# A change to a kernel

A Trainium2 kernel in raw Bass. Each change is traced through the code before it is run; then its result is given, and at the end why.

## The inputs

From the reference program:

~~~python
kernel_name = 'mk_metaformer_d4_conv_nhwc256_r2_9624d7'
~~~

The reference program's inputs, by name, type and shape:

~~~text
x: float32 [8, 32, 32, 128]
L0_conv_w1: float32 [128, 16]
L0_conv_b1: float32 [16]
L0_conv_w2: float32 [16, 128]
L0_conv_b2: float32 [128]
L0_conv_gamma: float32 [128]
L0_conv_beta: float32 [128]
L0_conv_moving_mean: float32 [128]
L0_conv_moving_var: float32 [128]
L0_ffn_gate_w: float32 [128, 8]
L0_ffn_gate_b: float32 [8]
L0_ffn_w1: float32 [8, 128, 512]
L0_ffn_b1: float32 [8, 512]
L0_ffn_w2: float32 [8, 512, 128]
L0_ffn_b2: float32 [8, 128]
L1_conv_W1: float32 [128, 32]
L1_conv_b1: float32 [32]
L1_conv_W2: float32 [32, 72]
L1_conv_b2: float32 [72]
L1_ffn_Wg: float32 [128, 8]
L1_ffn_bg: float32 [8]
L1_ffn_W1: float32 [8, 128, 512]
L1_ffn_b1: float32 [8, 512]
L1_ffn_W2: float32 [8, 512, 128]
L1_ffn_b2: float32 [8, 128]
L2_conv_base_weight: float32 [128, 128]
L2_conv_spline_weight: float32 [128, 128, 9]
L2_conv_spline_scaler: float32 [128, 128]
L2_conv_bn_base_gamma: float32 [128]
L2_conv_bn_base_beta: float32 [128]
L2_conv_bn_base_mean: float32 [128]
L2_conv_bn_base_var: float32 [128]
L2_conv_bn_spline_gamma: float32 [128]
L2_conv_bn_spline_beta: float32 [128]
L2_conv_bn_spline_mean: float32 [128]
L2_conv_bn_spline_var: float32 [128]
L2_ffn_gate_w: float32 [128, 8]
L2_ffn_gate_b: float32 [8]
L2_ffn_W1: float32 [8, 128, 256]
L2_ffn_b1: float32 [8, 256]
L2_ffn_W2: float32 [8, 256, 128]
L2_ffn_b2: float32 [8, 128]
L3_conv_W: float32 [128, 128]
L3_ffn_gate_w: float32 [128, 16]
L3_ffn_gate_b: float32 [16]
L3_ffn_w1: float32 [16, 128, 256]
L3_ffn_w2: float32 [16, 128, 256]
L3_ffn_w3: float32 [16, 256, 128]
~~~

## The kernel

This version passes the check below. Parts that the changes do not touch are left out, as marked.

~~~python
from contextlib import ExitStack
import numpy as np
import concourse.bass as bass
from concourse import mybir
ALU = mybir.AluOpType
ACT = mybir.ActivationFunctionType
AX = mybir.AxisListType
F32 = mybir.dt.float32
BF16 = mybir.dt.bfloat16
I32 = mybir.dt.int32
P = 128
C = 128
B, HH, WW = 8, 32, 32
IMG = HH * WW
N = B * IMG
NT = N // P
TPB = IMG // P
BANK = 512
# ... lines 19 to 32 left out
        self.base = 0
class Chain:
    def __init__(self, eng, sem, before):
        self.eng, self.sem, self.before, self.n = eng, sem, before, 0
    def note(self, ins):
        self.n += 1
        ins.then_inc(self.sem.h, 1)
    def settle(self):
        self.eng.wait_ge(self.sem.h, self.before + self.n)
    def link(self, ins):
        self.note(ins)
        self.settle()
def past(i, k):
    return not isinstance(i, int) or i >= k
# ... lines 47 to 63 left out
def spelled_out(n, unroll, body):
    for i in range(n):
        body(i, i % unroll)
class Core:
    def __init__(self, nc, ctx, ins, out):
        self.nc, self.ctx, self.ins, self.out = nc, ctx, ins, out
        self.sems = {}
        def sb(name, shape, dt=F32):
            return ctx.enter_context(nc.sbuf_tensor(name, shape, dt))
        self.sb = sb
        self.x = sb("residual", [P, NT, C])
        self.ch = sb("channel_major", [P, B * 34 * 34])
        self.rows0 = sb("rows_first_choice", [P, NT, ROW])
        self.rows1 = sb("rows_second_choice", [P, NT, ROW])
        self.wts = sb("expert_weights", [P, 12288])
        self.ps = ctx.enter_context(nc.psum_tensor("psum", [P, 8, BANK], F32))
        self.xn = self.flat(self.rows0)[:, 0:N].rearrange("p (t c) -> p t c", c=C)
        self.mixed = self.flat(self.rows1)[:, 0:N]
        self.ident = sb("identity", [P, P])
# ... lines 83 to 93 left out
        self.eps3, self.eps5, self.eps6, self.eps7 = (self.eps[:, j:j + 1] for j in range(4))
# ... lines 95 to 104 left out
    def flat(t):
        return t[:].rearrange("p t c -> p (t c)")
    def sem(self, name):
        if name not in self.sems:
            self.sems[name] = Sem(self.ctx.enter_context(self.nc.semaphore(name)))
        return self.sems[name]
    def advance(self, **counts):
        for name, n in counts.items():
            self.sems[name].base += n
def constants(k):
    nc = k.nc
    s_set = k.sem("const_set")
    s_made = k.sem("const_made")
    s_x = k.sem("x_loaded")
    x_dram = k.ins["x"].rearrange("b h w c -> (b h w) c").rearrange("(t p) c -> p t c", p=P)
    with ExitStack() as ctx, nc.Block() as block:
# ... lines 121 to 134 left out
        def _(dve):
            dve.memset(k.ident[:], 0.0).then_inc(s_set.h, 1)
# ... lines 137 to 148 left out
        def _(pool):
            pool.wait_ge(s_set.h, 4)
            pool.affine_select(out=k.ident[:], in_=k.ident[:], compare_op=ALU.not_equal, fill=1.0, base=0,
# ... lines 152 to 160 left out
            pool.iota(k.token_id[:], pattern=[[2 * P, NT], [1, 2]], base=0, channel_multiplier=2).then_inc(s_made.h, 1)
            pool.iota(k.token_id1[:], pattern=[[P, NT]], base=0, channel_multiplier=1)
    k.advance(const_set=5, const_made=8, x_loaded=16 * (B + 2))
STAT_OPS = 6
def finish_stats(dve, k, ch, tiles=slice(0, NT)):
    mean, var4, spare = k.mean[:, tiles], k.var4[:, tiles], k.rstd[:, tiles]
    def col(j):
        return k.stats[:, tiles, j]
    ch.note(dve.tensor_tensor(mean, col(1), col(4), ALU.add))
    ch.note(dve.tensor_tensor(var4, col(1), col(4), ALU.subtract))
    ch.note(dve.tensor_tensor(spare, col(2), col(5), ALU.add))
    ch.settle()
    ch.note(dve.tensor_scalar(mean, mean, 0.5, None, ALU.mult))
    ch.link(dve.tensor_tensor(var4, var4, var4, ALU.mult))
    ch.link(dve.scalar_tensor_tensor(out=var4, in0=spare, scalar=4.0 / C, in1=var4, op0=ALU.mult, op1=ALU.add))
# ... lines 176 to 185 stand in the diff
    def when(name, n):
# ... lines 187 to 207 stand in the diff
            for b in range(B):
                ch = Chain(dve, s["norm_step"], s["norm_step"].base + b * per)
                tiles = slice(b * TPB, (b + 1) * TPB)
# ... lines 211 to 219 stand in the diff
            ch.settle()
            finish_stats(dve, k, ch)
            dve.wait_ge(*when("root_ready", 1))
            dve.reciprocal(k.rstd[:], k.rstd[:]).then_inc(s["rstd_ready"].h, 1)
            dve.wait_ge(*when("rstd_ready", 1))
            dve.scalar_tensor_tensor(out=k.var4[:], in0=k.mean[:], scalar=-1.0, in1=k.rstd[:], op0=ALU.mult,
                                     op1=ALU.mult).then_inc(s["rstd_ready"].h, 1)
# ... lines 227 to 241 stand in the diff
                    bank, at = 2 * (b % 2) + t // 4, (t % 4) * P
                    ins = pe.transpose(k.ps[:, bank, at:at + P], k.xn[:, b * TPB + t, :], k.ident[:])
                ins.then_inc(s["turned"].h, 1)
        @block.scalar
        def _(act):
            act.wait_ge(*when("norm_step", B * per + STAT_OPS))
            act.activation(k.rstd[:], k.var4[:], ACT.Sqrt, bias=k.eps6, scale=0.25).then_inc(s["root_ready"].h, 1)
            act.wait_ge(*when("rstd_ready", 2))
# ... lines 250 to 259 stand in the diff
                if padded:
                    ins = act.activation(ch4[:, b, 1:33, 1:33], turned.rearrange("p a (h w) -> p (a h) w", w=WW), ACT.Copy)
                else:
                    ins = act.activation(k.ch[:, b * IMG:(b + 1) * IMG], turned.rearrange("p a n -> p (a n)"), ACT.Copy)
                ins.then_inc(s["turned_copied"].h, 1)
            normalise(0)
            for b in range(B):
# ... lines 267 to 276 stand in the diff
        k.advance(border_cleared=1)
def ffn_inputs(k, layer):
    i = k.ins
    if layer == 0:
        return i["L0_ffn_gate_w"], i["L0_ffn_gate_b"], i["L0_ffn_w1"], i["L0_ffn_b1"], i["L0_ffn_w2"], i["L0_ffn_b2"]
    if layer == 1:
        return i["L1_ffn_Wg"], i["L1_ffn_bg"], i["L1_ffn_W1"], i["L1_ffn_b1"], i["L1_ffn_W2"], i["L1_ffn_b2"]
    if layer == 2:
        return i["L2_ffn_gate_w"], i["L2_ffn_gate_b"], i["L2_ffn_W1"], i["L2_ffn_b1"], i["L2_ffn_W2"], i["L2_ffn_b2"]
    return i["L3_ffn_gate_w"], i["L3_ffn_gate_b"], i["L3_ffn_w1"], i["L3_ffn_w2"], i["L3_ffn_w3"], None
ROUTE_STATS = 1 + TPB + STAT_OPS
class Router:
    BANK_A, BANK_B = 6, 7
    def __init__(self, k, layer, ctx, mixed, mixed_ready, room=None):
        nc, f = k.nc, FFN[layer]
        self.k, self.nc, self.layer, self.f = k, nc, layer, f
        self.mixed, self.mixed_ready = mixed, mixed_ready
        self.E, self.K = E, K = f["E"], f["K"]
        self.T = N * K // P + E
# ... lines 296 to 301 left out
        self.s = {n: k.sem(n) for n in names}
        taken = 0
        def sb(name, shape, dt=F32):
            nonlocal taken
            size = int(np.prod(shape[1:]))
            if room is None or dt == BF16 or taken + size > room.shape[1]:
                return ctx.enter_context(nc.sbuf_tensor(f"{name}_{layer}", shape, dt))[:]
            view = room[:, taken:taken + size]
            taken += size
            view = view if dt == F32 else view.bitcast(dt)
            if len(shape) == 2:
                return view
            letters = "abc"[:len(shape) - 1]
            return view.rearrange(f"p ({' '.join(letters)}) -> p {' '.join(letters)}",
                                  **{x: n for x, n in zip(letters, shape[1:])})
        self.gw = sb("gate_w", [P, E])
        self.gb = sb("gate_b", [P, E])
        self.turned = sb("turned_rows", [P, IMG])
# ... lines 320 to 335 left out
        self.ntf = sb("tiles", [P, 3, E])
        self.plan = self.turned[:, 0:3 * 144].rearrange("p (a n) -> p a n", a=3)
        self.rows = [k.rows0, k.rows1]
    def when(self, name, n):
        return self.s[name].h, self.s[name].base + n
# ... lines 341 to 349 left out
    def load_weights(self, sp):
        for dst, src in expert_weight_loads(self.k, self.layer):
            sp.dma_start(dst, src).then_inc(self.s["weights_loaded"].h, 16)
    def turn_back(self, pe, b):
        sem, n = self.mixed_ready(b)
        pe.wait_ge(sem.h, n)
# ... lines 356 to 358 left out
        for t in range(TPB):
            bank, at = (self.BANK_A, self.BANK_B)[t // 4], (t % 4) * P
            ins = pe.transpose(self.k.ps[:, bank, at:at + P], mixed[:, t * P:(t + 1) * P], self.k.ident[:])
        ins.then_inc(self.s["mix_turned"].h, 1)
    def turn_rows(self, pe, b):
        pe.wait_ge(*self.when("rows_ready", b + 1))
        for t in range(TPB):
            bank, at = (self.BANK_A, self.BANK_B)[t // 4], (t % 4) * P
# ... lines 367 to 387 left out
    def reset(self, dve):
        dve.memset(self.k.counts[:], 0.0).then_inc(self.s["route_reset"].h, 1)
        dve.memset(self.msk[:], 0.0).then_inc(self.s["route_reset"].h, 1)
        dve.wait_ge(*self.when("route_reset", 2))
    def add(self, dve, b):
        k, tiles = self.k, slice(b * TPB, (b + 1) * TPB)
        ch = Chain(dve, self.s["add_step"], self.s["add_step"].base + b * ROUTE_STATS)
        dve.wait_ge(*self.when("mix_turned", b + 1))
        xs = k.x[:, tiles, :].rearrange("p t c -> p (t c)")
        both = k.ps[:, self.BANK_A:self.BANK_B + 1, :].rearrange("p a n -> p (a n)")
# ... lines 398 to 403 left out
    def norm(self, dve, b):
        k, tiles = self.k, slice(b * TPB, (b + 1) * TPB)
        dve.wait_ge(*self.when("route_root", b + 1))
        dve.reciprocal(k.rstd[:, tiles], k.rstd[:, tiles]).then_inc(self.s["route_rstd"].h, 1)
# ... lines 408 to 412 left out
        for c in range(self.K):
            src = k.token_id1[:, tiles] if self.K == 1 else k.token_id[:, tiles, c]
# ... lines 415 to 418 left out
        ch = Chain(dve, self.s["choose_step"], self.s["choose_step"].base + b * self.choose_ops)
# ... lines 420 to 442 left out
    def place(self, dve, b):
        k, E, K, f = self.k, self.E, self.K, self.f
        oh, pos, tmp, exo, wsum = self.oh, self.pos, self.tmp, self.exo, self.wsum
        tiles = slice(b * TPB, (b + 1) * TPB)
        ch = Chain(dve, self.s["place_step"], self.s["place_step"].base + b * self.place_ops)
# ... lines 448 to 470 left out
        dve.tensor_copy(k.rows0[:, tiles, C + 1], w0).then_inc(self.s["slots_ready"].h, 1)
        if K == 2:
            dve.tensor_tensor(k.rows1[:, tiles, C + 1], w0, exo[:, :, E], ALU.mult).then_inc(self.s["slots_ready"].h, 1)
# ... lines 474 to 476 left out
        ch = Chain(dve, self.s["plan_step"], self.s["plan_step"].base)
# ... lines 478 to 502 left out
    def root(self, act, b):
        k, tiles = self.k, slice(b * TPB, (b + 1) * TPB)
        act.wait_ge(*self.when("add_step", (b + 1) * ROUTE_STATS))
        act.activation(k.rstd[:, tiles], k.var4[:, tiles], ACT.Sqrt, bias=k.eps5,
                       scale=0.25).then_inc(self.s["route_root"].h, 1)
    def keep_rows(self, act, b):
        k, tiles = self.k, slice(b * TPB, (b + 1) * TPB)
# ... lines 510 to 521 left out
    def send(self, pool, b):
        K = self.K
# ... lines 524 to 563 left out
    def done(self):
        E, K = self.E, self.K
        self.k.advance(mix_turned=B, add_step=B * ROUTE_STATS, route_root=B, route_rstd=B, rows_ready=B, rows_turned=B,
                       rows_kept=B, rows_copied=B if K == 2 else 0, gate_loaded=32, logits_ready=B,
                       choose_step=B * self.choose_ops, chosen=B, exp_ready=B, ranked=B,
                       place_step=B * self.place_ops, slots_ready=K * B, rows_sent=16 * (NT * K + E), pads_ready=1,
                       plan_step=self.plan_ops, route_reset=2)
# ... lines 571 to 594 left out
def experts(k, layer):
    nc, f = k.nc, FFN[layer]
    E, K, F = f["E"], f["K"], f["F"]
    T = N * K // P + E
    J = F // P
# ... lines 600 to 605 left out
    s = {n: k.sem(n) for n in names}
    s_row = [k.sem(f"slot_rows{r}") for r in range(RING)]
    s_out = [k.sem(f"results_sent{r}") for r in range(RING)]
# ... lines 609 to 612 left out
    def when(name, n):
        return s[name].h, s[name].base + n
    with ExitStack() as ctx, nc.Block() as block:
        def sb(name, shape, dt=F32):
            return ctx.enter_context(nc.sbuf_tensor(f"{name}_{layer}", shape, dt))
# ... lines 618 to 634 left out
        def _(sp):
# ... lines 636 to 642 left out
            def load(t, u):
# ... lines 644 to 646 left out
                sp.dma_start(rt[:, u, :], k.dispatched[bass.ds(row, P), :]).then_inc(s_row[u].h, 16)
            steps(sp, T, RING, load)
        @block.tensor
        def _(pe):
            if b2 is not None:
                pe.wait_ge(*when("bias_loaded", 16 * 5))
                pe.transpose(k.ps[:, PSY, 0:E * J], brows[:], k.ident[0:E * J, 0:E * J]).then_inc(s["bias_turned"].h, 1)
                pe.wait_ge(*when("bias_kept", 1))
            pe.wait_ge(k.sem("weights_loaded").h, k.sem("weights_loaded").base + loads)
            def turn_rows(t, u):
                pe.wait_ge(s_row[u].h, s_row[u].base + (t - u) * (16 // RING) + 16)
                pe.transpose(k.ps[:, PSX + u % 2, 0:P], rt[:, u, 0:C], k.ident[:]).then_inc(s["x_turned"].h, 1)
# ... lines 659 to 688 left out
        def _(act):
            if b2 is not None:
                act.wait_ge(*when("bias_turned", 1))
                act.activation(bcol[:], k.ps[:, PSY, 0:E * J], ACT.Copy).then_inc(s["bias_kept"].h, 1)
                act.wait_ge(*when("bias_kept", 1))
            act.wait_ge(k.sem("weights_loaded").h, k.sem("weights_loaded").base + loads)
            def copy_weights(t, u):
# ... lines 696 to 698 left out
                act.activation(wc[:, u % 2, :], first[:, bass.ds(e, 1), :].rearrange("p a f -> p (a f)"),
                               ACT.Copy).then_inc(s["w_copied"].h, 1)
            def activate(t, u):
# ... lines 702 to 711 left out
                for j in range(J):
                    cols = slice(j * P, (j + 1) * P)
                    ins = act.activation(hs[:, u % HB, cols], k.ps[:, PSH + u % 2, cols], f["act"],
                                         bias=bcol[:, bass.ds(e * J + j, 1)])
# ... lines 716 to 723 left out
        def _(dve):
# ... lines 725 to 742 left out
            def scale(t, u):
# ... lines 744 to 774 left out
        def _(pool):
            last = pool.to_reg(N * K - 1)
            def send(t, u):
                pool.wait_ge(*when("y_scaled", t + 1))
                pool.indirect_dma_start(
                    out=k.returned[0:N * K, :],
                    out_offset=bass.IndirectOffsetOnAxis(ap=rt[:, u, C:C + 1].bitcast(I32), axis=0),
                    in_=ys[:, u, :], in_offset=None, bounds_check=last, oob_is_err=False).then_inc(s_out[u].h, 16)
            spelled_out(T, RING, send)
            for u in range(RING):
                pool.wait_ge(s_out[u].h, s_out[u].base + 16 * uses[u])
    k.advance(x_turned=T, x_copied=T, w_copied=T, hidden_ready=T, act_ready=T,
              y_ready=T, y_scaled=T, weights_loaded=loads)
    if gated:
        k.advance(gated_ready=T)
    if f["guard"]:
        k.advance(guard_step=7 * T)
    if b2 is not None:
        k.advance(bias_split=5, bias_loaded=16 * 5, bias_turned=1, bias_kept=1)
    for r in range(RING):
        s_row[r].base += 16 * uses[r]
        s_out[r].base += 16 * uses[r]
def load_columns(sp, sem, dst, vectors):
    for j, v in enumerate(vectors):
        sp.dma_start(dst[:, j:j + 1], v.rearrange("(c a) -> c a", a=1)).then_inc(sem.h, 16)
# ... lines 800 to 808 stand in the diff
    SIDE = 47
    slope_scale = 0.1 / LN2
    norm_scale = slope_scale * float(np.sqrt(5.0) * LN2)
    xch = k.ch[:, 0:N].rearrange("p (b n) -> p b n", b=B)
    slope = k.flat(k.rows0).rearrange("p (b n) -> p b n", b=B)[:, :, 0:IMG]
    energy = k.mixed.rearrange("p (b n) -> p b n", b=B)
    with ExitStack() as ctx, nc.Block() as block:
        def sb(name, shape, dt=F32):
            return ctx.enter_context(nc.sbuf_tensor(name, shape, dt))
        w = k.wts[:]
        pad = w[:, 0:SIDE * SIDE].rearrange("p (h w) -> p h w", w=SIDE)
        tmp = w[:, 2210:2210 + 47 * 46]
        s2 = w[:, 4372:4372 + 46 * 46].rearrange("p (h w) -> p h w", w=46)
        s4 = w[:, 6488:6488 + 44 * 44].rearrange("p (h w) -> p h w", w=44)
# ... lines 823 to 829 stand in the diff
        b1 = sb("squeeze_b", [RED, 1])
        rng = sb("range", [P, 2, B])
        rngall = sb("range_all", [P, 2, B])
        inv = sb("range_inverse", [P, B])
        lowest = sb("lowest", [P, B])
        sums = sb("slope_sums", [P, B])
        sq = sb("squeezed", [P, B])
        hid = sb("squeeze_hidden", [RED, B])
        exc = sb("excite", [P, B])
        gain = sb("gain", [P, B])
        bn = sb("bn_scale", [P, 4])
        route = Router(k, 0, ctx, lambda b: energy[:, b, :], lambda b: (s["mix_used"], s["mix_used"].base + b + 1),
                       room=w[:, 8192:10024])
        @block.sync
        def _(sp):
            load_columns(sp, s["mix_loaded"], vec, [i["L0_conv_b2"], i["L0_conv_gamma"], i["L0_conv_beta"],
                                                    i["L0_conv_moving_mean"], i["L0_conv_moving_var"]])
            sp.dma_start(w1[:], i["L0_conv_w1"]).then_inc(s["mix_loaded"].h, 16)
# ... lines 848 to 860 stand in the diff
            dve.tensor_scalar(rng[:, 1, :], rng[:, 1, :], -1.0, None, ALU.mult).then_inc(s["mix_range"].h, 1)
            dve.wait_ge(*when("mix_allmax", 1))
            ch.link(dve.tensor_tensor(inv[:], rngall[:, 0, :], rngall[:, 1, :], ALU.add))
# ... lines 864 to 898 stand in the diff
            ch.link(dve.tensor_tensor(bn[:, 2:3], bn[:, 1:2], vec[:, 3:4], ALU.mult))
            ch.link(dve.tensor_tensor(bn[:, 2:3], vec[:, 2:3], bn[:, 2:3], ALU.subtract))
# ... lines 901 to 973 stand in the diff
            act.activation(hid[:], k.ps[0:RED, 0, 0:B], ACT.Relu, bias=b1[:]).then_inc(s["mix_excite"].h, 1)
            act.wait_ge(*when("mix_mm", 2))
# ... lines 976 to 1001 stand in the diff
            for b in range(B - 1):
                route.turn_back(pe, b)
                route.turn_rows(pe, b)
                route.gate(pe, b)
                route.rank(pe, b)
            route.finish_tensor(pe)
    route.done()
def mixer_involution(k):
    nc, i = k.nc, k.ins
    RED = i["L1_conv_W1"].shape[1]
    TAPS = 9
    GROUPS = i["L1_conv_W2"].shape[1] // TAPS
    GC = C // GROUPS
    PER = 2 * TAPS
    names = ("inv_loaded", "inv_prep", "inv_bias", "inv_ones", "inv_hidden", "inv_biased", "inv_kernel", "inv_product",
             "inv_sum", "inv_stored")
    s = {n: k.sem(n) for n in names}
    loads = 16 * (4 * 2 + 2)
    def when(name, n):
        return s[name].h, s[name].base + n
    ch4 = k.ch[:].rearrange("p (b h w) -> p b h w", b=B, h=34)
    with ExitStack() as ctx, nc.Block() as block:
        def sb(name, shape, dt=F32):
            return ctx.enter_context(nc.sbuf_tensor(name, shape, dt))
        tail = slice(7 * TPB * ROW, 7 * TPB * ROW + 2 * BANK)
        hid = k.flat(k.rows0)[:, tail].rearrange("p (a n) -> p a n", a=2)
# ... lines 1028 to 1037 left out
        route = Router(k, 1, ctx, mixed, lambda b: (s["inv_stored"], s["inv_stored"].base + 2 * (b + 1)))
# ... lines 1039 to 1045 left out
        def _(sp):
            for g in range(4):
                rows = slice(RED * g, RED * (g + 1))
                sp.dma_start(w2[rows, :], i["L1_conv_W2"]).then_inc(s["inv_loaded"].h, 16)
                sp.dma_start(b1[rows, :], i["L1_conv_b1"].rearrange("(c a) -> c a", a=1)).then_inc(s["inv_loaded"].h, 16)
# ... lines 1051 to 1068 left out
        def _(pe):
# ... lines 1070 to 1076 left out
            def hidden(b, half):
                if 2 * b + half:
                    pe.wait_ge(*when("inv_biased", 2 * b + half))
                pe.matmul(k.ps[:, 0, :].rearrange("p (h w) -> p h w", w=WW), w1r[:].rearrange("p a r -> p (a r)"),
                          window(b, half, 1, 1), start=True, stop=True).then_inc(s["inv_hidden"].h, 1)
            def kernel_entries(b, n):
                half, tap = n // TAPS, n % TAPS
                if tap == 0:
                    pe.wait_ge(*when("inv_biased", 2 * b + half + 1))
                if b * PER + n >= 3:
                    pe.wait_ge(*when("inv_product", b * PER + n - 2))
                rows = slice(RED * (tap % 4), RED * (tap % 4 + 1))
                pe.matmul(k.ps[:, 1 + n % 3, :], w2x[rows, tap * P:(tap + 1) * P], hid[rows, half, :],
                          start=True, stop=True).then_inc(s["inv_kernel"].h, 1)
            def add_up(b, n):
                half, tap = n // TAPS, n % TAPS
                if tap == 0 and b:
                    pe.wait_ge(*when("inv_stored", 2 * b + half - 1))
# ... lines 1095 to 1112 left out
        def _(act):
            act.wait_ge(*when("inv_loaded", loads))
            def bias(b, half):
                act.wait_ge(*when("inv_hidden", 2 * b + half + 1))
                if b:
                    act.wait_ge(*when("inv_kernel", (b - 1) * PER + (half + 1) * TAPS))
                act.activation(hid[:, half, :], k.ps[:, 0, :], ACT.Identity, bias=b1[:]).then_inc(s["inv_biased"].h, 1)
            def store(b, half):
                act.wait_ge(*when("inv_sum", b * PER + (half + 1) * TAPS))
                act.activation(mixed(b)[:, half * BANK:(half + 1) * BANK], k.ps[:, 4 + half, :],
                               ACT.Copy).then_inc(s["inv_stored"].h, 1)
# ... lines 1124 to 1138 left out
        def _(dve):
# ... lines 1140 to 1151 left out
            for b in range(B):
                for n in range(PER):
                    half, tap = n // TAPS, n % TAPS
# ... lines 1155 to 1157 left out
                    dve.scalar_tensor_tensor(
                        out=prods[n % 3].rearrange("p (h w) -> p h w", w=WW),
                        in0=k.ps[:, 1 + n % 3, :].rearrange("p (h w) -> p h w", w=WW), scalar=b2[:, tap:tap + 1],
                        in1=window(b, half, tap // 3, tap % 3), op0=ALU.add, op1=ALU.mult).then_inc(s["inv_product"].h, 1)
# ... lines 1162 to 1164 left out
def mixer_spline(k):
# ... lines 1166 to 1171 left out
    s = {n: k.sem(n) for n in names}
    def when(name, n):
        return s[name].h, s[name].base + n
    with ExitStack() as ctx, nc.Block() as block:
        def sb(name, shape, dt=F32):
            return ctx.enter_context(nc.sbuf_tensor(name, shape, dt))
# ... lines 1178 to 1182 left out
        bn = sb("spline_bn", [P, 2, 4])
# ... lines 1184 to 1188 left out
        route = Router(k, 2, ctx, lambda b: k.ch[:, b * IMG:(b + 1) * IMG],
                       lambda b: (s["spl_bn"], s["spl_bn"].base + 2 * (b + 1)))
# ... lines 1191 to 1204 left out
        def _(dve):
# ... lines 1206 to 1226 left out
            def to_unit_range(c, u):
                if c >= 2:
                    dve.wait_ge(*when("spl_abs", KN * (c - 1)))
                dve.tensor_scalar(xu[:, u, :], k.ch[:, c * BANK:(c + 1) * BANK], rng[:, 0:1], rng[:, 2:3],
                                  ALU.subtract, ALU.mult).then_inc(s["spl_v"].h, 1)
# ... lines 1232 to 1255 left out
        def _(act):
# ... lines 1257 to 1263 left out
            def base(c, u):
# ... lines 1265 to 1267 left out
                act.activation(silu[:, u, :], k.ps[:, u, :], ACT.Silu, scale=bn[:, 0, 1:2],
                               bias=bn[:, 0, 2:3]).then_inc(s["spl_silu"].h, 1)
# ... lines 1270 to 1305 left out
def mixer_attention(k):
# ... lines 1307 to 1310 left out
    def when(name, n):
        return s[name].h, s[name].base + n
    xft = k.ch[:, 0:N]
    with ExitStack() as ctx, nc.Block() as block:
        def sb(name, shape, dt=F32):
            return ctx.enter_context(nc.sbuf_tensor(name, shape, dt))
# ... lines 1317 to 1319 left out
        def mixed(b):
            at = (b - 1) * IMG if b else N
            return k.ch[:, at:at + IMG]
        route = Router(k, 3, ctx, mixed, lambda b: (s["att_out"], s["att_out"].base + 2 * (b + 1)))
# ... lines 1324 to 1373 left out
        def _(dve):
            def norms(b):
                for t in range(b * TPB + 1, (b + 1) * TPB, 2):
                    ins = dve.scalar_tensor_tensor(out=r2_tiles[:, t // 2 % 8, :], in0=k.xn[:, t, :], scalar=1.0,
                                                   in1=k.xn[:, t, :], op0=ALU.mult, op1=ALU.mult,
                                                   accum_out=ssq[:, t:t + 1])
# ... lines 1380 to 1394 left out
            def squares(b, u):
                for h in range(2):
                    for j in range(KEYS):
                        n = h * KEYS + j
                        dve.wait_ge(*when("att_relu", b * 2 * KEYS + n + 1))
                        if past(b, 1) or n >= 2:
                            dve.wait_ge(*when("att_y", b * 2 * KEYS + n - 1))
                        dve.tensor_tensor(r2[:, n % 2, :], rel[:, n % 2, :], rel[:, n % 2, :],
                                          ALU.mult).then_inc(s["att_square"].h, 1)
                        route.vector_between(dve, b, n, 2 * KEYS)
                    dve.wait_ge(*when("att_y", b * 2 * KEYS + (h + 1) * KEYS))
                    dve.tensor_copy(mixed(b)[:, h * BANK:(h + 1) * BANK], k.ps[:, 4 + h, :]).then_inc(s["att_out"].h, 1)
# ... lines 1407 to 1410 left out
        def _(pe):
            pe.wait_ge(*when("att_loaded", 16))
            def values(b, u):
                if past(b, 2):
                    pe.wait_ge(*when("att_copied", b - 1))
                for t in range(TPB):
                    bank, at = 4 + 2 * u + t // 4, (t % 4) * P
# ... lines 1418 to 1421 left out
                for t in range(TPB):
                    bank, at = 2 * u + t // 4, (t % 4) * P
# ... lines 1424 to 1455 left out
    src = k.returned[:].rearrange("(t p k) c -> p t (k c)", p=P, k=2)
# ... lines 1457 to 1477 left out
def build(nc, ins, out, upto=99):
# ... lines 1479 to 1482 left out
        for layer in range(4):
# ... lines 1484 to 1502 left out
    arrays, ins = {}, {}
# ... lines 1504 to 1506 left out
        ins[name] = nc.dram_tensor(f"in_{name}", a.shape, F32, kind="ExternalInput").ap()
# ... lines 1508 to 1511 left out
~~~

## The check

Each version is built for the chip and then run in the instruction-level simulator with its race detector on. The run must end, and the outputs must be finite and agree with the reference within bounds. A version can fail by a data race, a semaphore race, a deadlock, NaN or inf, wrong values, a read of memory that it has not written, or a refusal by the build. The simulator fills memory that was never written with NaN and refuses most reads of bytes that still belong to an earlier tile. The race detector takes semaphore waits and drains, with what follows from them, as order. Queue order serves between TensorE's matmuls and transposes, except in the row-tile case below; on another engine it does not order a compute instruction's write after an earlier compute instruction's read, whatever the distance. It also counts as data races, when nothing orders them, two engines on one PSUM bank and 32-partition quadrant, reads included; two matmuls from different row tiles of one tiling mode into one bank and quadrant; and two Pool instructions in which different Q7 cores both read or both write the same 16 partitions, the cores being counted from each operand's start partition. A wait on an engine's compute instruction covers its earlier compute instructions. Most reads of SBUF or PSUM bytes last written under another tensor's name are refused, padding included.

## Change 1, to the kernel above

~~~diff
--- before.py
+++ after.py
@@ -176,10 +176,10 @@
 def norm_mixer(k, layer):
     nc = k.nc
     choices = FFN[layer - 1]["K"] if layer else 0
-    names = ("rows_back0", "rows_back1", "choices_added", "norm_step", "root_ready", "rstd_ready", "norm_even", "norm_odd",
+    names = ("choices_added", "norm_step", "root_ready", "rstd_ready", "norm_most", "norm_rest",
              "turned", "turned_copied", "border_cleared")
     s = {n: k.sem(n) for n in names}
-    s_back = [s["rows_back0"], s["rows_back1"]]
+    s_back = [k.sem(f"rows_back{b}") for b in range(B)]
     padded = layer == 1
     per = min(choices, 1) + TPB
     ch4 = k.ch[:].rearrange("p (b h w) -> p b h w", b=B, h=34)
@@ -187,21 +187,21 @@
         return s[name].h, s[name].base + n
     with ExitStack() as ctx, nc.Block() as block:
         if choices:
-            back = ctx.enter_context(nc.sbuf_tensor(f"back_{layer}", [P, 2, TPB, choices * C], F32))
+            size = TPB * choices * C
+            rooms = [k.wts[:, j * size:(j + 1) * size] for j in range(B - 2)]
+            rooms += [k.flat(k.rows1)[:, j * size:(j + 1) * size] for j in range(2)]
+            back = [r.rearrange("p (t c) -> p t c", t=TPB) for r in rooms]
             src = k.returned[0:N * choices, :].rearrange("(t p k) c -> p t (k c)", p=P, k=choices)
             @block.sync
             def _(sp):
                 for b in range(B):
-                    if b >= 2:
-                        sp.wait_ge(*when("norm_step", (b - 2) * per + 1))
-                    sp.dma_start(back[:, b % 2], src[:, b * TPB:(b + 1) * TPB, :]).then_inc(s_back[b % 2].h, 16)
+                    sp.dma_start(back[b], src[:, b * TPB:(b + 1) * TPB, :]).then_inc(s_back[b].h, 16)
         if choices == 2:
             @block.gpsimd
             def _(pool):
                 for b in range(B):
-                    pool.wait_ge(s_back[b % 2].h, s_back[b % 2].base + 16 * (b // 2 + 1))
-                    rows = back[:, b % 2]
-                    pool.tensor_tensor(rows[:, :, 0:C], rows[:, :, 0:C], rows[:, :, C:2 * C],
+                    pool.wait_ge(s_back[b].h, s_back[b].base + 16)
+                    pool.tensor_tensor(back[b][:, :, 0:C], back[b][:, :, 0:C], back[b][:, :, C:2 * C],
                                        ALU.add).then_inc(s["choices_added"].h, 1)
         @block.vector
         def _(dve):
@@ -211,9 +211,9 @@
                 if choices == 2:
                     dve.wait_ge(*when("choices_added", b + 1))
                 elif choices:
-                    dve.wait_ge(s_back[b % 2].h, s_back[b % 2].base + 16 * (b // 2 + 1))
+                    dve.wait_ge(s_back[b].h, s_back[b].base + 16)
                 if choices:
-                    ch.link(dve.tensor_tensor(k.x[:, tiles, :], k.x[:, tiles, :], back[:, b % 2, :, 0:C], ALU.add))
+                    ch.link(dve.tensor_tensor(k.x[:, tiles, :], k.x[:, tiles, :], back[b][:, :, 0:C], ALU.add))
                 for t in range(b * TPB, (b + 1) * TPB):
                     ch.note(dve.bn_stats(k.stats[:, t, :], k.x[:, t, :]))
             ch = Chain(dve, s["norm_step"], s["norm_step"].base + B * per)
@@ -227,15 +227,15 @@
             if padded:
                 dve.memset(k.ch[:], 0.0).then_inc(s["border_cleared"].h, 1)
             for b in range(B):
-                for t in range(b * TPB, (b + 1) * TPB, 2):
+                for t in (b * TPB + j for j in range(TPB) if j % 4 != 3):
                     ins = dve.tensor_scalar(k.xn[:, t, :], k.x[:, t, :], k.mean[:, t:t + 1], k.rstd[:, t:t + 1],
                                             ALU.subtract, ALU.mult)
-                ins.then_inc(s["norm_even"].h, 1)
+                ins.then_inc(s["norm_most"].h, 1)
         @block.tensor
         def _(pe):
             for b in range(B):
-                pe.wait_ge(*when("norm_even", b + 1))
-                pe.wait_ge(*when("norm_odd", b + 1))
+                pe.wait_ge(*when("norm_most", b + 1))
+                pe.wait_ge(*when("norm_rest", b + 1))
                 if b >= 2:
                     pe.wait_ge(*when("turned_copied", b - 1))
                 for t in range(TPB):
@@ -250,10 +250,10 @@
             if padded:
                 act.wait_ge(*when("border_cleared", 1))
             def normalise(b):
-                for t in range(b * TPB + 1, (b + 1) * TPB, 2):
+                for t in range(b * TPB + 3, (b + 1) * TPB, 4):
                     ins = act.activation(k.xn[:, t, :], k.x[:, t, :], ACT.Identity, scale=k.rstd[:, t:t + 1],
                                          bias=k.var4[:, t:t + 1])
-                ins.then_inc(s["norm_odd"].h, 1)
+                ins.then_inc(s["norm_rest"].h, 1)
             def keep(b):
                 act.wait_ge(*when("turned", b + 1))
                 turned = k.ps[:, 2 * (b % 2):2 * (b % 2) + 2, :]
@@ -267,10 +267,10 @@
                 if b + 1 < B:
                     normalise(b + 1)
                 keep(b)
-    k.advance(norm_step=B * per + STAT_OPS, root_ready=1, rstd_ready=2, norm_even=B, norm_odd=B, turned=B,
+    k.advance(norm_step=B * per + STAT_OPS, root_ready=1, rstd_ready=2, norm_most=B, norm_rest=B, turned=B,
               turned_copied=B)
-    if choices:
-        k.advance(rows_back0=16 * B // 2, rows_back1=16 * B // 2)
+    for b in range(B):
+        s_back[b].base += 16 if choices else 0
     if choices == 2:
         k.advance(choices_added=B)
     if padded:
@@ -800,9 +800,8 @@
 def mixer_fractal(k):
     nc, i = k.nc, k.ins
     RED = i["L0_conv_w1"].shape[1]
-    names = ("mix_loaded", "mix_v", "mix_range", "mix_allmax", "mix_pad", "mix_boxes", "mix_logs", "mix_pool",
-             "mix_slope", "mix_squares", "mix_energy", "mix_sq1", "mix_sq2", "mix_prep", "mix_mm", "mix_excite",
-             "mix_root", "mix_sig", "mix_sim", "mix_out", "mix_pool2", "mix_used")
+    names = ("mix_loaded", "mix_v", "mix_range", "mix_allmax", "mix_logs", "mix_contrast", "mix_squares", "mix_energy",
+             "mix_sq1", "mix_prep", "mix_mm", "mix_excite", "mix_sig", "mix_root", "mix_sim", "mix_used", "mix_minus")
     s = {n: k.sem(n) for n in names}
     def when(name, n):
         return s[name].h, s[name].base + n
@@ -823,7 +822,9 @@
         s8 = w[:, 8424:8424 + 40 * 40].rearrange("p (h w) -> p h w", w=40)
         logs = sb("logs", [P, 4, IMG])
         s16 = logs[:, 3, :].rearrange("p (h w) -> p h w", w=WW)
-        con = [w[:, 10024:11048], w[:, 11048:12072], k.ch[:, N:N + IMG]]
+        minus = sb("minus_identity", [P, P])
+        contrast = [k.ps[:, 2 * j:2 * j + 2, :].rearrange("p a n -> p (a n)") for j in range(3)]
+        sqr = [w[:, 10024:11048], w[:, 11048:12072], k.ch[:, N:N + IMG]]
         vec = sb("mix_vectors", [P, 8])
         w1 = sb("squeeze_w", [P, RED])
         w2 = sb("excite_w", [RED, P])
@@ -848,13 +849,15 @@
             sp.dma_start(w2[:], i["L0_conv_w2"]).then_inc(s["mix_loaded"].h, 16)
             sp.dma_start(b1[:], i["L0_conv_b1"].rearrange("(c a) -> c a", a=1)).then_inc(s["mix_loaded"].h, 16)
             sp.wait_ge(*when("mix_loaded", 16 * 8))
-            sp.wait_ge(*when("mix_logs", B))
+            sp.wait_ge(*when("mix_logs", 4 * B))
             route.load_gate(sp)
             route.load_weights(sp)
-        BOX = 10
+        BOX = 9
+        PRE = 7
         @block.vector
         def _(dve):
             ch = Chain(dve, s["mix_v"], s["mix_v"].base)
+            dve.tensor_scalar(minus[:], k.ident[:], -1.0, None, ALU.mult).then_inc(s["mix_minus"].h, 1)
             ch.note(dve.memset(pad, 0.0))
             ch.note(dve.tensor_reduce(rng[:, 0, :], xch, AX.X, ALU.max))
             ch.link(dve.tensor_reduce(rng[:, 1, :], xch, AX.X, ALU.min))
@@ -864,35 +867,39 @@
             ch.link(dve.tensor_scalar(inv[:], inv[:], 1e-7, None, ALU.add))
             ch.link(dve.reciprocal(inv[:], inv[:]))
             ch.link(dve.tensor_scalar(lowest[:], rngall[:, 1, :], -1.0, None, ALU.mult))
-            pre = k.fractal_pre = ch.n
-            def boxes(b, u):
-                ch = Chain(dve, s["mix_v"], s["mix_v"].base + pre + b * BOX)
-                one = bass.ds(b, 1)
-                src = xch[:, one, :].rearrange("p a (h w) -> p (a h) w", w=WW)
-                ch.link(dve.tensor_scalar(pad[:, 7:39, 7:39], src, lowest[:, one], inv[:, one], ALU.subtract, ALU.mult))
-                if past(b, 1):
-                    dve.wait_ge(*when("mix_logs", b))
+            assert ch.n == PRE
+            def make_slope(b):
+                dve.wait_ge(*when("mix_squares", 5 * b + 3))
+                dve.scalar_tensor_tensor(out=slope[:, b, :], in0=contrast[0], scalar=3.0, in1=slope[:, b, :], op0=ALU.mult,
+                                         op1=ALU.add, accum_out=sums[:, b:b + 1]).then_inc(s["mix_sim"].h, 1)
+            for b in range(B):
+                ch = Chain(dve, s["mix_v"], s["mix_v"].base + PRE + b * BOX)
+                src = xch[:, b, :].rearrange("p (h w) -> p h w", w=WW)
+                ch.link(dve.tensor_scalar(pad[:, 7:39, 7:39], src, lowest[:, b:b + 1], inv[:, b:b + 1],
+                                          ALU.subtract, ALU.mult))
                 def double(out, src, rows, cols, shift):
                     t = tmp[:, 0:rows * (cols - shift)].rearrange("p (h w) -> p h w", h=rows)
                     ch.link(dve.tensor_tensor(t, src[:, :, 0:cols - shift], src[:, :, shift:cols], ALU.add))
-                    ins = dve.tensor_tensor(out, t[:, 0:rows - shift, :], t[:, shift:rows, :], ALU.add)
-                    ch.link(ins)
+                    ch.link(dve.tensor_tensor(out, t[:, 0:rows - shift, :], t[:, shift:rows, :], ALU.add))
+                if b:
+                    dve.wait_ge(*when("mix_logs", 4 * b - 3))
                 double(s2, pad, 47, 47, 1)
+                if b:
+                    dve.wait_ge(*when("mix_logs", 4 * b - 2))
                 double(s4, s2, 46, 46, 2)
+                if b:
+                    make_slope(b - 1)
+                    dve.wait_ge(*when("mix_logs", 4 * b - 1))
                 double(s8, s4, 44, 44, 4)
-                if past(b, 1):
-                    dve.wait_ge(*when("mix_pool", 5 * b))
+                if b:
+                    dve.wait_ge(*when("mix_contrast", 3 * b))
                 double(s16, s8, 40, 40, 8)
-                dve.wait_ge(*when("mix_pool", b * 5 + 2))
-                ch.link(dve.scalar_tensor_tensor(out=slope[:, one, :].rearrange("p a n -> p (a n)"), in0=con[0],
-                                                 scalar=3.0, in1=con[1], op0=ALU.mult, op1=ALU.add,
-                                                 accum_out=sums[:, one]))
-            spelled_out(B, 1, boxes)
+                assert ch.n == BOX
+            make_slope(B - 1)
             ch = Chain(dve, s["mix_prep"], s["mix_prep"].base)
-            dve.wait_ge(*when("mix_v", pre + B * BOX))
+            dve.wait_ge(*when("mix_sim", B))
             dve.wait_ge(*when("mix_loaded", 16 * 8))
-            ch.note(dve.tensor_scalar(sq[:], sums[:], slope_scale / IMG, None, ALU.mult))
-            dve.wait_ge(s["mix_prep"].h, s["mix_prep"].base + 1)
+            ch.link(dve.tensor_scalar(sq[:], sums[:], slope_scale / IMG, None, ALU.mult))
             dve.wait_ge(*when("mix_sq1", 1))
             ch.link(dve.reciprocal(bn[:, 1:2], bn[:, 0:1]))
             ch.link(dve.tensor_tensor(bn[:, 1:2], bn[:, 1:2], vec[:, 1:2], ALU.mult))
@@ -901,73 +908,73 @@
             ch.link(dve.tensor_scalar(bn[:, 3:4], bn[:, 1:2], slope_scale, None, ALU.mult))
             dve.wait_ge(*when("mix_excite", 2))
             ch.link(dve.tensor_tensor(gain[:], inv[:], exc[:], ALU.mult))
-            def blend(b, u):
-                one = bass.ds(b, 1)
-                at = energy[:, one, :].rearrange("p a n -> p (a n)")
-                dve.wait_ge(*when("mix_root", 2 * (b + 1)))
-                c2 = Chain(dve, s["mix_sim"], s["mix_sim"].base + b * 6)
+            route.reset(dve)
+            BLEND = 6
+            for b in range(B):
+                at, sig = energy[:, b, :], sqr[b % 2]
+                dve.wait_ge(*when("mix_root", b + 1))
+                c2 = Chain(dve, s["mix_sim"], s["mix_sim"].base + B + b * BLEND)
                 c2.link(dve.tensor_scalar(logs[:, 0, :], at, 1e-7, None, ALU.add))
                 if b:
                     route.add(dve, b - 1)
                 c2.link(dve.reciprocal(logs[:, 0, :], logs[:, 0, :]))
                 if b:
                     route.norm(dve, b - 1)
-                c2.note(dve.tensor_tensor(logs[:, 0, :], con[2], logs[:, 0, :], ALU.mult))
-                c2.link(dve.tensor_scalar(logs[:, 1, :], xch[:, b, :], lowest[:, one], gain[:, one],
+                c2.note(dve.tensor_tensor(logs[:, 0, :], slope[:, b, :], logs[:, 0, :], ALU.mult))
+                c2.link(dve.tensor_scalar(logs[:, 1, :], xch[:, b, :], lowest[:, b:b + 1], gain[:, b:b + 1],
                                           ALU.subtract, ALU.mult))
+                c2.link(dve.tensor_tensor(logs[:, 2, :], logs[:, 1, :], sig, ALU.subtract))
                 if b:
                     route.choose(dve, b - 1)
-                dve.wait_ge(*when("mix_sig", b + 1))
-                c2.link(dve.tensor_tensor(logs[:, 2, :], logs[:, 1, :], con[0], ALU.subtract))
                 c2.link(dve.tensor_tensor(logs[:, 3, :], logs[:, 0, :], logs[:, 2, :], ALU.mult))
+                assert c2.n == BLEND
+                dve.tensor_tensor(at, logs[:, 1, :], logs[:, 3, :], ALU.subtract).then_inc(s["mix_used"].h, 1)
                 if b:
                     route.place(dve, b - 1)
-                dve.tensor_tensor(at, logs[:, 1, :], logs[:, 3, :], ALU.subtract).then_inc(s["mix_used"].h, 1)
-            route.reset(dve)
-            spelled_out(B, 1, blend)
+                dve.wait_ge(*when("mix_used", b + 1))
             route.finish_vector(dve)
         @block.gpsimd
         def _(pool):
             pool.wait_ge(*when("mix_range", 1))
             pool.partition_all_reduce(rngall[:].rearrange("p a b -> p (a b)"), rng[:].rearrange("p a b -> p (a b)"), P,
                                       bass.bass_isa.ReduceOp.max).then_inc(s["mix_allmax"].h, 1)
-            def contrasts(b, u):
-                ch = Chain(pool, s["mix_pool"], s["mix_pool"].base + b * 5)
-                pool.wait_ge(*when("mix_logs", b + 1))
-                if past(b, 1):
-                    pool.wait_ge(*when("mix_squares", 4 * b))
-                L = [logs[:, j, :] for j in range(4)]
-                ch.note(pool.tensor_tensor(con[0], L[3], L[0], ALU.subtract))
-                ch.note(pool.tensor_tensor(con[1], L[2], L[1], ALU.subtract))
-                ch.note(pool.tensor_tensor(L[3], L[3], L[0], ALU.add))
-                ch.note(pool.tensor_tensor(L[2], L[2], L[1], ALU.add))
-                ch.settle()
-                ch.note(pool.tensor_tensor(con[2], L[3], L[2], ALU.subtract))
-                at = energy[:, bass.ds(b, 1), :].rearrange("p a n -> p (a n)")
+            for b in range(B):
                 c2 = Chain(pool, s["mix_energy"], s["mix_energy"].base + b * 3)
-                pool.wait_ge(*when("mix_squares", 4 * (b + 1)))
-                c2.link(pool.tensor_tensor(con[0], con[0], con[1], ALU.add))
-                c2.link(pool.tensor_tensor(con[0], con[0], con[2], ALU.add))
-                c2.link(pool.tensor_tensor(at, con[0], at, ALU.mult))
-            spelled_out(B, 1, contrasts)
+                pool.wait_ge(*when("mix_squares", 5 * (b + 1)))
+                c2.link(pool.tensor_tensor(sqr[0], sqr[0], sqr[1], ALU.add))
+                c2.link(pool.tensor_tensor(sqr[0], sqr[0], sqr[2], ALU.add))
+                c2.link(pool.tensor_tensor(energy[:, b, :], sqr[0], energy[:, b, :], ALU.mult))
             route.send_all(pool)
         @block.scalar
         def _(act):
-            def logs_of(b, u):
-                one = bass.ds(b, 1)
-                act.wait_ge(s["mix_v"].h, s["mix_v"].base + k.fractal_pre + b * BOX + BOX - 1)
-                if past(b, 1):
-                    act.wait_ge(*when("mix_pool", 5 * b))
-                for j, view in enumerate((s2[:, 7:39, 7:39], s4[:, 6:38, 6:38], s8[:, 4:36, 4:36], s16)):
-                    ins = act.activation(logs[:, j, :].rearrange("p (h w) -> p h w", w=WW), view, ACT.Ln, bias=k.eps7)
-                ins.then_inc(s["mix_logs"].h, 1)
-                act.wait_ge(*when("mix_pool", 5 * (b + 1)))
-                act.wait_ge(s["mix_v"].h, s["mix_v"].base + k.fractal_pre + (b + 1) * BOX)
-                for j, scale in ((0, 0.5 ** 0.5), (1, 0.5 ** 0.5), (2, 0.5)):
-                    act.activation(con[j], con[j], ACT.Square, scale=scale).then_inc(s["mix_squares"].h, 1)
-                act.activation(energy[:, one, :].rearrange("p a n -> p (a n)"), slope[:, one, :].rearrange("p a n -> p (a n)"), ACT.Square,
-                               scale=norm_scale).then_inc(s["mix_squares"].h, 1)
-            spelled_out(B, 1, logs_of)
+            views = (s2[:, 7:39, 7:39], s4[:, 6:38, 6:38], s8[:, 4:36, 4:36], s16)
+            def log(b, j):
+                act.wait_ge(*when("mix_v", PRE + b * BOX + 1 + 2 * (j + 1)))
+                if b and j == 0:
+                    act.wait_ge(*when("mix_contrast", 3 * b))
+                act.activation(logs[:, j, :].rearrange("p (h w) -> p h w", w=WW), views[j], ACT.Ln,
+                               bias=k.eps7).then_inc(s["mix_logs"].h, 1)
+            def squares(b):
+                if b:
+                    act.wait_ge(*when("mix_energy", 3 * b))
+                for j, scale in ((1, 0.5 ** 0.5), (0, 0.5 ** 0.5), (2, 0.5)):
+                    act.wait_ge(*when("mix_contrast", 3 * b + (1, 0, 2).index(j) + 1))
+                    act.activation(sqr[j], contrast[j], ACT.Square, scale=scale).then_inc(s["mix_squares"].h, 1)
+                    if j == 1:
+                        act.activation(slope[:, b, :], contrast[1], ACT.Copy).then_inc(s["mix_squares"].h, 1)
+            def square_slope(b):
+                act.wait_ge(*when("mix_sim", b + 1))
+                act.activation(energy[:, b, :], slope[:, b, :], ACT.Square, scale=norm_scale).then_inc(s["mix_squares"].h, 1)
+            for b in range(B):
+                if b:
+                    squares(b - 1)
+                for j in range(3):
+                    log(b, j)
+                if b:
+                    square_slope(b - 1)
+                log(b, 3)
+            squares(B - 1)
+            square_slope(B - 1)
             act.wait_ge(*when("mix_loaded", 16 * 8))
             act.activation(bn[:, 0:1], vec[:, 4:5], ACT.Sqrt, bias=k.eps3).then_inc(s["mix_sq1"].h, 1)
             act.wait_ge(*when("mix_mm", 1))
@@ -976,26 +983,47 @@
             act.activation(exc[:], k.ps[:, 1, 0:B], ACT.Sigmoid, bias=vec[:, 0:1]).then_inc(s["mix_excite"].h, 1)
             act.wait_ge(*when("mix_energy", 3 * B))
             act.wait_ge(*when("mix_prep", 6))
-            def roots(b, u):
-                one = bass.ds(b, 1)
-                at = energy[:, one, :].rearrange("p a n -> p (a n)")
-                sl = slope[:, one, :].rearrange("p a n -> p (a n)")
-                if past(b, 1):
-                    act.wait_ge(*when("mix_used", b))
-                act.activation(at, at, ACT.Sqrt).then_inc(s["mix_root"].h, 1)
-                act.activation(con[2], sl, ACT.Square, scale=norm_scale).then_inc(s["mix_root"].h, 1)
+            def gates(b):
+                if b >= 2:
+                    act.wait_ge(*when("mix_used", b - 1))
+                act.activation(sqr[b % 2], slope[:, b, :], ACT.Sigmoid, scale=bn[:, 3:4],
+                               bias=bn[:, 2:3]).then_inc(s["mix_sig"].h, 1)
+                act.wait_ge(*when("mix_sig", 2 * b + 1))
+                act.activation(slope[:, b, :], slope[:, b, :], ACT.Square, scale=norm_scale).then_inc(s["mix_sig"].h, 1)
+                act.activation(energy[:, b, :], energy[:, b, :], ACT.Sqrt).then_inc(s["mix_root"].h, 1)
+            gates(0)
+            for b in range(B):
                 if b:
                     route.root(act, b - 1)
-                act.activation(con[0], sl, ACT.Sigmoid, scale=bn[:, 3:4], bias=bn[:, 2:3]).then_inc(s["mix_sig"].h, 1)
+                if b + 1 < B:
+                    gates(b + 1)
                 if b:
                     route.keep_rows(act, b - 1)
                     route.exp(act, b - 1)
-            spelled_out(B, 1, roots)
             route.finish_scalar(act)
         @block.tensor
         def _(pe):
+            pe.wait_ge(*when("mix_minus", 1))
+            plus = k.ident[:]
+            terms = {1: ((plus, 2), (minus[:], 1)), 0: ((plus, 3), (minus[:], 0)),
+                     2: ((plus, 3), (plus, 0), (minus[:], 2), (minus[:], 1))}
+            for b in range(B):
+                pe.wait_ge(*when("mix_logs", 4 * b + 3))
+                if b:
+                    pe.wait_ge(*when("mix_squares", 5 * b))
+                    pe.wait_ge(*when("mix_sim", b))
+                for n, (j, parts) in enumerate(terms.items()):
+                    if n == 1:
+                        pe.wait_ge(*when("mix_logs", 4 * b + 4))
+                    for half in range(2):
+                        for m, (weights, scale) in enumerate(parts):
+                            ins = pe.matmul(k.ps[:, 2 * j + half, :], weights,
+                                            logs[:, scale, half * BANK:(half + 1) * BANK],
+                                            start=(m == 0), stop=(m == len(parts) - 1))
+                    ins.then_inc(s["mix_contrast"].h, 1)
             pe.wait_ge(*when("mix_loaded", 16 * 8))
             pe.wait_ge(*when("mix_prep", 1))
+            pe.wait_ge(*when("mix_squares", 5 * B))
             pe.matmul(k.ps[0:RED, 0, 0:B], w1[:], sq[:], start=True, stop=True).then_inc(s["mix_mm"].h, 1)
             pe.wait_ge(*when("mix_excite", 1))
             pe.matmul(k.ps[:, 1, 0:B], w2[:], hid[:], start=True, stop=True).then_inc(s["mix_mm"].h, 1)
~~~

### Trace

1. Hunks in order.
- `norm_mixer` names: per-batch `rows_back0..7`, with `norm_most`/`norm_rest`.
- Landing rooms move to `k.wts` (6) and `k.rows1` (2). The SP wait is dropped, and the Pool and DVE waits are re-indexed.
- Tile split becomes 3:1 between DVE and ACT; the advances follow.
- `mixer_fractal`: new semaphore names, `minus`, contrasts in PSUM banks 0-5, `sqr` in the old `con` bytes.
- SP waits on `mix_logs` 4*B. The box chain is 9 with PRE 7, and `make_slope` is added.
- Blend is reordered, Pool keeps only the energy sum, ACT gets `log`/`squares`/`square_slope`/`gates`, and PE gets the contrast matmuls.

2. Do the rooms fit? With choices 2, size = 8*2*128 = 2048. Six rooms end at 12288, exactly the width of `wts`; two end at 4096 in `rows1`, which holds at least N = 8192. With choices 1, size is 1024. `xn` lies in `rows0`, so it is disjoint. Each room is written once, so the dropped `norm_step` wait guarded only reuse. Earlier readers of `wts` and `rows1` are in previous blocks, and the dispatch that read `rows1` precedes the experts' results. The writers are DMAs under the names `expert_weights` and `rows_second_choice`.

3. Do the counts match? Each `rows_back` gets 16 against `base + 16`, and the base moves by 16 only if `choices`. Pool adds in place on the same partitions, and DVE waits `choices_added` b+1. DVE normalises tiles 0,1,2,4,5,6 and ACT tiles 3,7: all eight. PE waits for both. Closed.

4. Box chain. Before the boxes: memset, max, min, then add, 1e-7, reciprocal, lowest = 7 = PRE. One box is pad plus 4*2 = 9. `log(b,j)` waits 7+9b+3, +5, +7, +9, which are the ends of s2, s4, s8, s16. Reuse for b=1: s2 waits `mix_logs` 1, s4 2, s8 3; s16 waits `mix_contrast` 3. For b=7 these are 25, 26, 27, 21. The s16 bytes are `logs[3]`, read by PE only in contrasts 0 and 2, both inside that count. `log(b,0)` also waits 3b, so rewriting `logs[0..2]` is ordered after the PE reads.

5. PSUM banks. Contrast 1 is banks 2-3, contrast 0 is 0-1, contrast 2 is 4-5; every matmul writes one 512-column fp32 bank and starts its own group. Contrast 1 needs logs 1 and 2, covered by 4b+3; the others need log 3, covered by 4b+4. ACT takes them in order 1,0,2, with `(1,0,2).index(j)+1` = 1,2,3. The Trainium skill's PSUM page treats even two readers on one bank and quadrant as a collision. Can DVE's `make_slope` read banks 0-1 beside ACT? It waits `mix_squares` 5b+3: square 1, copy, square 0. ACT then touches only banks 4-5. PE's next batch waits 5b squares and `mix_sim` b, so both readers are finished.

6. Operands. `make_slope` has one PSUM input and one SBUF input. The `slope` bytes are first written by the ACT copy (second count), which 5b+3 covers. The result is 3*(L3-L0)+(L2-L1), as before. Contrast 2 is L3+L0-L2-L1, as before. `minus` comes from `ident`, and PE waits `mix_minus`. Its zeros multiply finite logs, so no NaN arises.

7. Could the loop lock? For b=1, ACT `squares(0)` needs contrasts 1-3, which need logs 1-4, made at b=0. DVE makes s2 and s4, then `make_slope(0)` waits squares 3, issued before `log(1,0)`. `log(1,2)` needs s8, after `make_slope(0)`; `square_slope(0)` needs `mix_sim` 1; `log(1,3)` needs s16. Pool b=0 waits 5. PE b=1 needs logs 7, squares 5, sim 1. At the end, `make_slope(7)` waits 38, supplied by `squares(7)`, and `square_slope(7)` gives 40. No cycle.

8. `sqr` and `energy`. `squares(b)` waits `mix_energy` 3b, so Pool has finished with all three buffers. Pool waits 5(b+1), after the squared slope. SP's loads wait 32 logs: the last log follows s16, hence every read of pad, tmp, s2, s4, s8 is covered, including s4 and s8 where they overlap the room at 8192:10024. `sqr` at 10024 and up keeps the old `con` place.

9. Prep. `mix_prep` 1 is sq, after `mix_sim` 8; 6 is `bn[:,3:4]`; gain is 7. PE's bank 0 and 1 matmuls wait `mix_prep` 1 and `mix_squares` 40, so both contrast readers are done.

10. Gates and blend. ACT enters with energy 24. The sigmoid fills `sqr[b%2]`, ACT waits `mix_sig` 2b+1, then squares the slope in place, then takes the root. From b=2 it waits `mix_used` b-1, after the sigmoid's read in blend b-2. Blend starts on `mix_root` b+1, covering all three. Its chain is 1,2,3,4,5,6 at base+8+6b. The unsettled third op is covered by the fourth's wait. The final write reads logs 1 and 3, and the loop-end `mix_used` wait precedes their rewriting.

11. ACT/DVE order at b=1: add(0) waits PE's turn from `mix_used` 1, root(0) follows add, and gates(2) waits `mix_used` 1, already given. keep_rows(0) then serves choose. At b=7 `gates` is skipped. No cycle.

12. `mix_used` now rises before `route.place(b-1)`. Could `turn_back(b)` overwrite what place reads in banks 6-7? PE passes rank(b-1) first, but place's read would need a wait of its own. Lines 356-358 of `turn_back` and place's reads are left out; the printed lines show neither a read of those banks in place nor the absence of a wait. Would place write over energy b in `rows1`? Only if layer 0 has K = 2, and the old code's rewrite of energy b would then already clash with the rows of b-1 being sent; that points to K = 1. This stays the open risk.

13. Space: `minus` adds 512 bytes and the `back` tensor goes. Semaphores grow by a few.

14. The counts, banks and buffer lifetimes hold. The riskiest new access is DVE's read of banks 0-1 beside ACT and PE, closed by `when("mix_squares", 5 * b + 3)` and PE's `mix_sim` wait. The remaining doubt is the early `mix_used`, which would show as a data race on banks 6-7. The forecast is a pass.

Verdict before the run: it passes the check (chance of passing: 75 in 100).

### Result

The version passed the check.

## Why change 1 passed

A near version failed with a data race:

~~~text
PsumBankConflict: PSUM bank conflict (core 0): DVE READ(psum) and the earlier Activation READ(psum) both use PSUM bank 0, partitions 0-31, and nothing orders them: the earlier instruction is Activation instruction #31 and engine DVE is only synchronized with Activation instructions through #29.
Prior Instruction I-1725 : ACT Activation wait:S[mix_contrast]>=2 out=[dt.float32@expert_weights_set+10024:[[12288, 128], [1, 1024]]] in=[dt.float32@psum_set:[[4096, 128], [1, 1024]], 0, 0.7071067811865476, 0] func=ActivationFunctionType.Square  update:S[mix_squares]++1
[cut]
~~~

From that version to this one (the hunks that bear on the fault; 4 others are left out):

~~~diff
--- before.py
+++ after.py
@@ -870,8 +870,6 @@
             assert ch.n == PRE
             def make_slope(b):
-                dve.wait_ge(*when("mix_contrast", 3 * b + 2))
-                dve.tensor_scalar(slope[:, b, :], contrast[0], 3.0, None, ALU.mult).then_inc(s["mix_sim"].h, 1)
-                dve.wait_ge(*when("mix_sim", 2 * b + 1))
-                dve.scalar_tensor_tensor(out=slope[:, b, :], in0=slope[:, b, :], scalar=1.0, in1=contrast[1], op0=ALU.mult,
+                dve.wait_ge(*when("mix_squares", 5 * b + 3))
+                dve.scalar_tensor_tensor(out=slope[:, b, :], in0=contrast[0], scalar=3.0, in1=slope[:, b, :], op0=ALU.mult,
                                          op1=ALU.add, accum_out=sums[:, b:b + 1]).then_inc(s["mix_sim"].h, 1)
             for b in range(B):
@@ -963,6 +961,8 @@
                     act.wait_ge(*when("mix_contrast", 3 * b + (1, 0, 2).index(j) + 1))
                     act.activation(sqr[j], contrast[j], ACT.Square, scale=scale).then_inc(s["mix_squares"].h, 1)
+                    if j == 1:
+                        act.activation(slope[:, b, :], contrast[1], ACT.Copy).then_inc(s["mix_squares"].h, 1)
             def square_slope(b):
-                act.wait_ge(*when("mix_sim", 2 * (b + 1)))
+                act.wait_ge(*when("mix_sim", b + 1))
                 act.activation(energy[:, b, :], slope[:, b, :], ACT.Square, scale=norm_scale).then_inc(s["mix_squares"].h, 1)
             for b in range(B):
@@ -1011,6 +1011,6 @@
                 pe.wait_ge(*when("mix_logs", 4 * b + 3))
                 if b:
-                    pe.wait_ge(*when("mix_squares", 4 * b))
-                    pe.wait_ge(*when("mix_sim", 2 * b))
+                    pe.wait_ge(*when("mix_squares", 5 * b))
+                    pe.wait_ge(*when("mix_sim", b))
                 for n, (j, parts) in enumerate(terms.items()):
                     if n == 1:
~~~

The easiest place to break was DVE's read of `contrast[0]` (banks 0-1) beside ACT's `Square` of the same banks. The check counts two engines on one bank and 32-partition quadrant as a race, reads included. The Trainium skill's PSUM page says the same of the chip.

The near version let `make_slope` go on `when("mix_contrast", 3 * b + 2)`. That orders DVE after PE, not after ACT's `Square`, and the same count releases ACT. The message names the pair: a DVE read of bank 0 and ACT's `Square` with `wait:S[mix_contrast]>=2`, writing at 10024, which is `sqr[0]` in batch 0. DVE was ordered through ACT #29 and the square was #31.

This version waits `when("mix_squares", 5 * b + 3)`. ACT's increments per batch are square 1, the added `ACT.Copy` of `contrast[1]` into `slope`, square 0, square 2 and the slope's square. So 5b+3 means that ACT has left banks 0-3, and its remaining contrast read is in banks 4-5. The copy also moves DVE's second operand into SBUF, so DVE no longer reads banks 2-3. PE waits 5b squares and `mix_sim` b before it rewrites the contrasts.

The trace in hindsight. The forecast was right. Step 5 decided it: the wait on 5b+3, and PE's waits on both readers.

False steps:
- Step 5, "every matmul writes one 512-column fp32 bank and starts its own group": `start=(m == 0)` starts a group only on its first matmul. Each half has 2, 2 and 4 matmuls for contrasts 1, 0 and 2: 16 matmuls in 6 groups per batch.
- Step 1, "Pool keeps only the energy sum": it also keeps `partition_all_reduce` and `route.send_all`.
- Step 13, "Semaphores grow by a few": the printed lists give 11 to 17 and 22 to 17, net one.

Step 12 rested on left-out lines and guessed that K = 1. The pass settles its doubt for the simulator: no race was reported on banks 6-7. Step 11's "keep_rows(0) then serves choose" also rests on left-out lines.

To carry over. When a change moves intermediates into PSUM and two engines read them, check that the later reader is ordered after the earlier reader's last access to that bank, not only after the matmul, and recount the semaphore if an instruction is added to its sequence.
